# A change to a kernel

A Trainium2 kernel in raw Bass. Each change is traced through the code before it is run; then its result is given, and at the end why.

## The inputs

From the reference program:

~~~python
kernel_name = 'mk_early_fusion_embed_d1_tok_img768_r4_87c1d6'
~~~

The reference program's inputs, by name, type and shape:

~~~text
x: float32 [32, 3, 96, 96]
x_txt: int32 [32, 128]
L0_tok_ln1_g: float32 [768]
L0_tok_ln1_b: float32 [768]
L0_tok_W_lin: float32 [768, 192]
L0_tok_b_lin: float32 [192]
L0_tok_ln2_g: float32 [192]
L0_tok_ln2_b: float32 [192]
L0_tok_pos_embedding: float32 [1, 37, 192]
L0_tok_cls_token: float32 [1, 1, 192]
L0_txt_atom_configs: float32 [119, 28]
L0_txt_subshell_embeds: float32 [28, 192]
L0_txt_occupancy_embeds: float32 [28, 192]
L0_attn_w_qkv: float32 [192, 576]
L0_attn_w_out: float32 [192, 192]
L0_ffn_Ws: float32 [192, 8]
L0_ffn_bs: float32 [8]
L0_ffn_W1: float32 [8, 192, 768]
L0_ffn_b1: float32 [8, 768]
L0_ffn_W2: float32 [8, 768, 192]
L0_ffn_b2: float32 [8, 192]
~~~

## The kernel

This version passes the check below. Parts that the changes do not touch are left out, as marked.

~~~python
from contextlib import ExitStack
import math
import numpy as np
import concourse.bass as bass
from concourse import mybir
F32 = mybir.dt.float32
F16 = mybir.dt.float16
U8 = mybir.dt.uint8
BF16 = mybir.dt.bfloat16
I32 = mybir.dt.int32
ALU = mybir.AluOpType
ACT = mybir.ActivationFunctionType
AX = mybir.AxisListType
P = 128
# ... lines 15 to 23 left out
D = 192
# ... lines 25 to 27 left out
E, F = 8, 768
FC = F // P
T = B * S
OB = -(-HG * SK // 32)
CAP = (T + P + 31) // 32 * 32
# ... lines 33 to 39 left out
RS = 6
NT = T // P + E
NW = NT // RS + 1
WB = (E - 1).bit_length()
# ... lines 44 to 59 left out
K_ID, K_TRI, K_KLO, K_K2M, K_K2A, K_VALID, K_IDS, K_BASE, K_FIRST, K_TILE, K_PART, K_PADID, K_HALF = (
    0, 128, 256, 257, 258, 259, 261, 263, 271, 287, 287 + NT, 288 + NT, 289 + NT)
K_QM, K_IOTA = 291 + NT, 292 + NT
K_END = 292 + NT + NAT
def shape_constants():
# ... lines 65 to 76 left out
    k[:, K_BASE:K_BASE + E] = CAP * np.arange(E)
    k[:, K_FIRST:K_FIRST + 2 * E] = np.tile(E - np.arange(E), 2)
    k[:, K_TILE:K_TILE + NT] = np.arange(NT)
# ... lines 80 to 90 left out
class Turn:
    def __init__(self, c, r=None, n=1):
        self.c, self.r, self.n = c, r, n
    def plus(self, d):
        return Turn(self.c + d, self.r, self.n)
    def lin(self, a, k=0):
        return a * self.c + k if self.r is None else self.r * (a * self.n) + (a * self.c + k)
    def of(self, m):
        return self.c // m if self.r is None else self.r * (self.n // m) + self.c // m
    def slot(self, m):
        return self.c % m
    def exists(self, count):
        return self.r is not None or 0 <= self.c < count
class Event:
    def __init__(self, sem, per=1):
        self.sem, self.per = sem, per
    def wait(self, eng, item, k=None):
        if item.r is None and item.c < 0:
            return
        eng.wait_ge(self.sem, item.lin(self.per, self.per if k is None else k))
def build(nc, x, x_txt, ln1_g, ln1_b, W_lin, b_lin, ln2_g, ln2_b, pos, cls_tok, cfg, sub_e, occ_e,
          w_qkv, w_out, Ws, bs, W1, b1, W2, b2, consts, out):
    ctx = ExitStack()
    with ctx:
# ... lines 115 to 126 left out
        routed = nc.dram_tensor("routed", (E * CAP + P, ROW), F32, kind="Internal").ap()
# ... lines 128 to 185 left out
        reached = sb("reached", [1, NT, E])
        tl_f = sb("tl_f", [1, 2, NT])
        tl = sb("tl", [1, NT], I32)
        queue = sb("queue", [1, NW + 1, RS])
# ... lines 190 to 199 left out
        R = [sb(f"r{i}", [P, ROW]) for i in range(RS)]
        xe = [sb(f"xe{i}", [P, D]) for i in range(2)]
        xs = [sb(f"xs{i}", [P, 3 * P], F16) for i in range(2)]
# ... lines 203 to 373 left out
        r_in = [sem(f"r_in{i}") for i in range(RS)]
        e_norm, e_round, e_rest, e_T, e_hi, e_lo = (ev("e_norm"), ev("e_round"), ev("e_rest"), ev("e_T"), ev("e_hi"),
# ... lines 376 to 383 left out
        e_out = [sem(f"e_out{i}") for i in range(RS)]
# ... lines 385 to 395 left out
        def attend_steps(eng, step):
            def at(i):
                step(*(i.plus(-d) for d in range(TAIL + 1)))
            for i in range(B + TAIL):
                at(Turn(i))
        def expert_steps(eng, step):
            def at(i):
                step(i, i.plus(-1), i.plus(-2))
            for i in range(RS):
                at(Turn(i))
            with eng.Fori(1, NT // RS) as r:
                for u in range(RS):
                    at(Turn(u, r, RS))
            for i in range(NT // RS * RS, NT + 2):
                at(Turn(i))
        def expert_reader(eng):
            known = {}
            def expert_of(t, item):
                word = t.c // RS, t.r is None
                if word not in known:
                    known[word] = eng.value_load(words[0:1, t.c // RS:t.c // RS + 1] if t.r is None
                                                 else words[0:1, bass.ds(t.of(RS), 1)],
                                                 min_val=0, max_val=(1 << (WB * (RS + 1))) - 1)
                u = item.c - t.c // RS * RS + 2
# ... lines 420 to 423 left out
        def pad_tiles(eng, half):
            eng.wait_ge(pads_i, 1)
            eng.wait_ge(pool_setup, 1)
            for e in range(half * E // 2, (half + 1) * E // 2):
                row = eng.value_load(pad_i[0:1, e:e + 1], min_val=0, max_val=E * CAP - P)
                eng.dma_start(routed[bass.ds(row, P), :], padrow[:]).then_inc(pads_out[half], 16)
        def weight_piece(s):
            w = Turn(s.c // 2, s.r, s.n // 2)
            if s.r is None:
# ... lines 433 to 444 left out
        def _(sp):
# ... lines 446 to 489 left out
            def load_values(q):
                s = q.slot(XS)
                src = q.c if q.r is None else q.lin(1)
# ... lines 493 to 502 left out
                h_sum.wait(sp, q.plus(-XS))
                vd = V[s][:, 1].rearrange("p (g j) d -> p g (j d)", j=HJ)
                vs = vimg[src][:, 0:H * 32].rearrange("r (g n) -> r g n", g=HG)
                sp.dma_start(vd[0:NIMG, :, 64:P], vs[:, :, 64:P]).then_inc(v_in[s], 16)
                sp.dma_start(vd[64:64 + NIMG, :, 0:64], vs[:, :, 0:64]).then_inc(v_in[s], 16)
                sp.dma_start(ximg[s][:], vimg[src][:, H * 32:VW]).then_inc(v_in[s], 16)
                sp.dma_start(tok[s][:], txtd[src].broadcast_to([NAT, P])).then_inc(v_in[s], 16)
            sp.wait_ge(idx_step, 3)
            sp.dma_start(txtd.rearrange("i a n -> i (a n)"), txt_f[:]).then_inc(txt_out, 16)
            for done in (tile_k2, tile_q1, tile_ql):
                sp.wait_ge(done, 1)
            for i in range(XS):
                sp.dma_start(mv[i][:, :, 0:NAT], tabmv[:, :, 0:NAT]).then_inc(mv_ready, 16)
            sp.wait_ge(tile_v, 1)
            sp.dma_start(vimg[:, NPATCH:NIMG, 0:H * 32].rearrange("i a n -> a i n"),
                         vtab[NAT:NAT + 1].rearrange("p h d -> p (h d)").unsqueeze(1).broadcast_to([1, B, H * 32]))\
                .then_inc(cls_out, 16)
            sp.dma_start(vimg[:, NPATCH:NIMG, H * 32:VW].rearrange("i a n -> a i n"),
                         tab[NAT:NAT + 1, :].unsqueeze(1).broadcast_to([1, B, DE])).then_inc(cls_out, 16)
            sp.wait_ge(pool_zeroed, 4)
            sp.wait_ge(b2_round, 2)
            sp.wait_ge(b2_split, 1)
            for n, v in enumerate((b2h, b2l)):
                sp.dma_start(b2d[n], v[:]).then_inc(b2_put, 16)
            sp.wait_ge(b2_put, 32)
            sp.dma_start(b2x[0:2, :], b2d.rearrange("n e d -> n (e d)")).then_inc(b2_put, 16)
            for i in range(G):
                window_out(i)
            def load_w1(e):
                w1_split.wait(sp, e.plus(-1))
                for half in range(2):
                    k = e.c // 2 * 3 + (2 if e.slot(2) else half)
                    sp.dma_start(wstage1[64 * half:64 * half + 64, :],
                                 w1_thirds[k if e.r is None else e.r * (e.n // 2 * 3) + k]).then_inc(w1_in.sem, 16)
            def load_w2(e):
                w2_split.wait(sp, e.plus(-1))
                sp.dma_start(wstage2[:].rearrange("p (c d) -> p c d", d=D),
                             w2_pieces[:, bass.ds((e.c if e.r is None else e.lin(1)) * 3, 3), :]).then_inc(w2_in.sem, 16)
            sp.wait_ge(counted, 1)
            sp.wait_ge(small_read, 7)
            sp.dma_start(maskd.rearrange("i a b n -> i (a b n)"), mask[:]).then_inc(mask_out, 16)
            for n in range(XS):
                load(Turn(n))
            for i in range(G, NWIN):
                window_out(i)
            for w in range(G):
                sp.wait_ge(win_out[w], 32)
            sp.wait_ge(late_ready, 5)
            load_w1(Turn(0))
            def step(l, m, q, a, w, p, n, s):
                if l.exists(B) and l.c >= XS:
                    load(l)
                if q.exists(B):
                    load_values(q)
                if a.exists(B):
                    e, _, _ = weight_piece(a)
                    if a.slot(2) == 0:
                        load_w2(e)
                    elif e.plus(1).exists(B // 2):
                        load_w1(e.plus(1))
# ... lines 563 to 579 stand in the diff
        def _(pool):
            pool.memset(wo[:], 0.0).then_inc(pool_zeroed, 1)
            pool.memset(halfs[:], -0.5)
            pool.memset(wsc[:], -1.0 / D)
            pool.memset(mean_w[:], -1.0 / (2 * C * P))
            pool.memset(cfg2[:], 0.0)
            pool.memset(to_last[:], 0.0).then_inc(pool_zeroed, 1)
            pool.wait_ge(pool_zeroed, 2)
            pool.memset(to_last[:, NAT:NAT + 1], 1.0).then_inc(pool_zeroed, 1)
            pool.memset(two[:], 0.0)
            pool.memset(b2x[:], 0.0)
            pool.memset(ones[:], 1.0).then_inc(ones_ready, 1)
            pool.memset(vtab[:], 0.0)
            pool.memset(log_scale[:], math.log(W_SCALE))
            pool.memset(padrow[:], 0.0).then_inc(pool_zeroed, 1)
            pool.wait_ge(pool_zeroed, 4)
            pool.memset(two[0:2, :], 1.0)
            pool.memset(vtab[:, :, DH:DH + 1], 1.0)
            pool.wait_ge(con_in, 16)
            pool.tensor_copy(padrow[:, C_ID:C_ID + 1].bitcast(I32), con[:, K_PADID:K_PADID + 1])
            pool.tensor_copy(count[:], con[:, K_BASE:K_BASE + E])
            pool.tensor_copy(ids[:], con[:, K_IDS:K_IDS + 2])
            pool.wait_ge(values_zeroed, 1)
            for i in range(G):
                last = pool.memset(vt[i][:, 0:H * 32].rearrange("p (h d) -> p h d", d=32)[:, :, DH:DH + 1], 1.0)
            last.then_inc(pool_setup, 1)
            def patch_deviation(i):
                pool.wait_ge(patch_stats, i + 1)
                pool.tensor_scalar(vari[:, i:i + 1], mvi[:, i:i + 1, 1], EPS, None, ALU.add).then_inc(patch_rstd, 1)
                pool.wait_ge(patch_rstd, 2 * i + 1)
                pool.tensor_tensor(rstdi[:, i:i + 1], vari[:, i:i + 1], halfs[0:PR, 0:1], ALU.pow).then_inc(patch_rstd, 1)
            def deviations(i):
                parts = (((P - 8, 0, 1), (PR, 1, 2)) if i == 0 else ((PR, 0, 2),) if i < NWIN else ((PR, 0, 1),))
                pool.wait_ge(tile_mean, i + 1)
                if i < NWIN:
                    pool.wait_ge(y_square, i + 1)
                for n, a, b in parts:
                    last = pool.tensor_scalar(varp[0:n, i, a:b], mvp[0:n, i, 1 + a:1 + b], EPS, None, ALU.add)
                last.then_inc(dev_var, 1)
                pool.wait_ge(dev_var, i + 1)
                for n, a, b in parts:
                    last = pool.tensor_tensor(rstdp[0:n, i, a:b], varp[0:n, i, a:b], halfs[0:n, a:b], ALU.pow)
                last.then_inc(dev_rstd, 1)
            def place(i):
                h, w = divmod(i, G)
                pool.wait_ge(pos_ready, 1)
                pool.wait_ge(y_scaled, i + 1)
                pool.tensor_tensor(vt[w][:, VW - D:VW], vt[w][:, VW - D:VW], posr[:, w, :], ALU.add).then_inc(img_ready, 1)
            def tile_scale(t):
                n = tile_rows(t)
                less = tab[0:n, E:EN] if t == 0 else vt[(t - 1) % G][:, H * 32 + E:H * 32 + EN]
                pool.wait_ge(dev_rstd, t + 1)
                pool.tensor_scalar(less, mvp[0:n, t, 0:1], -1.0, None, ALU.mult)
                pool.tensor_scalar(stdp[0:n, t:t + 1], varp[0:n, t, 0:1], rstdp[0:n, t, 0:1], 1.0 / W_SCALE, ALU.mult,
                                   ALU.mult).then_inc(tile_std, 1)
            def tile_keys(t):
                n = tile_rows(t)
                if t == 0:
                    dk, k = tabmv[:, 0::3, :], kh[0][:, 0:HG * n].rearrange("p (g n) -> p g n", n=n)
                else:
# ... lines 640 to 654 left out
            for j in range(NWIN + 4):
# ... lines 656 to 676 left out
                    wv = wqk_lo[:].rearrange("p k q (h t d) -> p k q h t d", h=H, t=2)[:, :, 1, :, 0, :]
                    pool.tensor_copy(wvl_lo[:, :, 0:D].rearrange("p k (h d) -> p k h d", d=DH), wv).then_inc(w_ready, 1)
                if j == 2:
                    pool.wait_ge(b2_round, 2)
                    pool.tensor_tensor(b2l[:], b2s[:], b2h[:], ALU.subtract).then_inc(b2_split, 1)
                if j == 3:
                    for i in range(2):
                        pool.memset(mxa[i][:], 0.0)
                        pool.memset(mxb[i][:], 0.0)
                if j == 4:
                    for done in (tile_k1, tile_q1, tile_ql, tile_qm, tile_k2):
                        pool.wait_ge(done, 1)
                    pool.wait_ge(patch_w_ready, 1)
                    for h in range(2):
                        pool.tensor_copy(ptm[h][:, :, :, NPATCH], spread(tabmv[:, :, NAT].unsqueeze(1), 1, IH))
                        pool.tensor_copy(pts[h][:, :, :, NPATCH],
                                         spread(tabst[:].rearrange("p g x n -> p (g x) n")[:, :, NAT].unsqueeze(1), 1, IH))\
                            .then_inc(cls_put, 1)
            def step(l, m, q, a, w, p, n, s):
                if a.exists(B) and a.slot(2) == 1:
                    e, cols, _ = weight_piece(a)
                    w1_scaled.wait(pool, e)
                    pool.tensor_tensor(w1_lo[:, cols], wstage1[:], w1_hi[:, cols], ALU.subtract).then_inc(w1_split.sem, 1)
                if w.exists(B) and w.slot(2) == 1:
                    e, _, cols = weight_piece(w)
                    w2_scaled.wait(pool, e)
                    pool.tensor_tensor(w2_lo[:, cols], wstage2[:], w2_hi[:, cols], ALU.subtract).then_inc(w2_split.sem, 1)
                if n.exists(B):
                    c = n.slot(XS)
                    ln2_stats.wait(pool, n)
                    ln2_rstd.wait(pool, n.plus(-1))
                    apart(pool, pool_apart)
                    pool.tensor_scalar(var2[:], sum2[:], 1.0 / D, EPS, ALU.mult, ALU.add).then_inc(ln2_rstd.sem, 1)
                    ln2_rstd.wait(pool, n, 1)
                    pool.tensor_tensor(hrow[c][:, :, H_RSTD], var2[:], halfs[:, 0:2], ALU.pow).then_inc(ln2_rstd.sem, 1)
                if p.exists(B):
                    v = p.slot(2)
                    pool.wait_ge(v_in[p.slot(XS)], p.of(XS) * 64 + 64)
                    by_token.wait(pool, p.plus(-2))
                    apart(pool, pool_apart)
                    pool.tensor_scalar(hot[v][:], tok[p.slot(XS)][:], con[0:NAT, K_PART:K_PART + 1], None, ALU.is_equal)\
                        .then_inc(tok_hot.sem, 1)
                if s.exists(B):
                    c, d = s.slot(XS), s.slot(2)
                    id_put.wait(pool, s.plus(-1))
                    apart(pool, pool_apart)
                    pool.tensor_copy(hrow[c][:, :, H_ID].bitcast(I32), ids[:]).then_inc(id_put.sem, 1)
                    pool.tensor_scalar(ids[:], ids[:], float(S), None, ALU.add).then_inc(id_put.sem, 1)
                    id_put.wait(pool, s)
                    slots.wait(pool, s)
                    prob.wait(pool, s)
                    ln2_rstd.wait(pool, s)
                    row_text.wait(pool, s)
                    apart(pool, pool_apart)
                    pool.indirect_dma_start(routed, bass.IndirectOffsetOnAxis(slot_i[d][:, 0:1], 0),
                                            hrow[c][:, 0, E:], None).then_inc(scattered[c], 16)
                    pool.indirect_dma_start(routed, bass.IndirectOffsetOnAxis(slot_i[d][0:NIMG, 1:2], 0),
                                            hrow[c][0:NIMG, 1, E:], None).then_inc(scattered[c], 16)
                if w.exists(B):
                    o_hi.wait(pool, w)
# ... lines 737 to 749 stand in the diff
        @block.scalar
        def _(act):
            act.dma_start(cfg_s[:], cfg).then_inc(atom_in, 16)
            act.dma_start(emb[:, 0, :], sub_e).then_inc(atom_in, 16)
            act.dma_start(emb[:, 1, :], occ_e).then_inc(atom_in, 16)
            act.dma_start(txt[:], x_txt).then_inc(atom_in, 16)
            act.dma_start(clsp[0:1, :], cls_tok[0]).then_inc(cls_in, 16)
            act.dma_start(clsp[1:2, :], pos[0, 0:1, :]).then_inc(cls_in, 16)
            act.wait_ge(con_in, 16)
            for i in range(G):
                last = act.activation(vt[i][:, 0:H * 32], con[0:PR, 0:H * 32], ACT.Copy, scale=0.0)
            last.then_inc(values_zeroed, 1)
            act.wait_ge(small, 2)
            act.activation(txtT[:], bank[3][:, 256:256 + B], ACT.Copy)
            act.activation(tab[:, EN:DE], bank[3][0:NAT + 1, 0:D], ACT.Copy).then_inc(small_read, 1)
            act.wait_ge(qkv_in, 16)
            for k in range(2):
                for t in range(2):
                    last = act.activation(wdup[:, k, :, t, :], wqkv[:, k, :].rearrange("p (h d) -> p h d", d=DH), ACT.Copy,
                                          scale=QK_SCALE)
            last.then_inc(w_ready, 1)
            act.wait_ge(w_ready, 1)
            act.activation(wqk_hi[:], wdup[:].rearrange("p k (q n) t d -> p k q (n t d)", q=2), ACT.Copy).then_inc(w_ready, 1)
            def patch_window(i):
                h, w = divmod(i, G)
                if w == 0:
                    act.wait_ge(image_in[h], 16 * C)
                if i >= 2:
                    act.wait_ge(pe_patchT, i - 1)
                act.activation(xni[i % 2][:].rearrange("p c (r q) -> p c r q", q=PATCH),
                               xi[h][:].rearrange("p c (r w) -> p c r w", r=PATCH)[:, :, :, w * PATCH:(w + 1) * PATCH]
                               .rearrange("p c (f r) q -> p (c f) r q", f=2), ACT.Copy).then_inc(patch_cut, 1)
            def patch_turned(i):
                act.wait_ge(pe_patchT, i + 1)
                if i >= 2:
                    act.wait_ge(pe_patchY, i - 1)
                for c in range(2):
                    last = act.activation(xTi[i % 2][:, 3 * c:3 * c + 3, :],
                                          bank[5 + c][:, 0:3 * PR].rearrange("p (c n) -> p c n", c=3), ACT.Copy)
                last.then_inc(act_patchT, 1)
            def y_squares(i):
                act.wait_ge(patch_y, i + 1)
                act.activation(square[0:PR, i % 2, :], yi[i % 2][:], ACT.Square, scale=float(D) ** -0.5,
                               accum_out=mvp[0:PR, i, 2:3])\
                    .then_inc(y_square, 1)
            def tile_round(t):
                n = tile_rows(t)
                act.wait_ge(tile_T, t + 1)
                if t >= 2:
                    act.wait_ge(tile_V, t - 1)
                act.activation(xh[t % 2][:, :, 0:n], bank[1][0:DK, 0:2 * n].rearrange("p (k n) -> p k n", k=2),
                               ACT.Copy).then_inc(tile_hi, 1)
            def tile_firsts(t):
                n = tile_rows(t)
                act.wait_ge(tile_K, t + 1)
                if t >= 2:
                    act.wait_ge(tile_k1, t - 1)
                    act.wait_ge(tile_k2, t - 1)
                act.activation(kh[t % 2][:, 0:HG * n], bank[4][:, 0:HG * n], ACT.Copy).then_inc(tile_kh, 1)
# ... lines 809 to 862 left out
                if j < IT:
                    sc_b.wait(act, a, j + 1)
                    act.activation(pb[a.slot(2)][j][:], bank[5][:, 0:HG * SK], ACT.Exp,
                                   scale=float(D) ** -0.5 / QK_SCALE ** 2).then_inc(exp_b.sem, 1)
            def step(l, m, q, a, w, p, n, s):
                if a.exists(B):
                    exps(a, 0)
                if n.exists(B):
                    c = n.slot(XS)
                    ln2_rstd.wait(act, n.plus(-1), 1)
                    row_text.wait(act, n)
                    h_sum.wait(act, n)
                    for t in (1, 0):
                        act.activation(square[:, t, :], hrow[c][:, t, EN:DE], ACT.Square, bias=hrow[c][:, t, E:EN],
                                       accum_out=sum2[:, t:t + 1]).then_inc(ln2_stats.sem, 1)
                if a.exists(B):
                    exps(a, 1)
                    e, d1, d2 = weight_piece(a)
                    loaded, stage, hi, cols, scaled = ((w1_in, wstage1, w1_hi, d1, w1_scaled),
                                                       (w2_in, wstage2, w2_hi, d2, w2_scaled))[a.slot(2)]
                    loaded.wait(act, e)
                    act.activation(hi[:, cols], stage[:], ACT.Copy, scale=W_SCALE).then_inc(scaled.sem, 1)
                if q.exists(B):
                    sc_a.wait(act, q.plus(-2))
                    max_rows.wait(act, q)
                    act.activation(q2[q.slot(2)][:].rearrange("p g n -> p (g n)"), bank[2][:, 0:HG * SK], ACT.Copy)\
                        .then_inc(q_st2.sem, 1)
                if a.exists(B):
                    exps(a, 2)
                    scaled.wait(act, e, 1)
                    act.activation(stage[:], stage[:], ACT.Copy, scale=W_SCALE).then_inc(scaled.sem, 1)
                    exps(a, 3)
                    pv.wait(act, a.plus(-XS))
                    times = seen_now[a.slot(XS)][:, 0:1]
                    act.activation(V[a.slot(XS)][0:NAT, 0, :, 0:DH + 1], vtab[0:NAT, :, 0:DH + 1], ACT.Copy, scale=times)\
                        .then_inc(v_out.sem, 1)
                if n.exists(B):
                    prob.wait(act, n.plus(-1), 1)
                    onehot.wait(act, n, 4)
                    act.activation(lge[:], lgd[:], ACT.Exp, bias=log_scale[:, 0:1]).then_inc(lg_exp.sem, 1)
                if w.exists(B):
                    o_proj.wait(act, w.plus(-1))
                    o_norm.wait(act, w)
                    act.activation(oth[:], ot[:], ACT.Copy).then_inc(o_hi.sem, 1)
                if p.exists(B):
                    c = p.slot(XS)
                    if p.plus(-XS).exists(B):
                        act.wait_ge(scattered[c], p.plus(-XS).of(XS) * 32 + 32)
                    by_token.wait(act, p)
                    act.activation(hrow[c][:, 0, 0:DE], bank[3][:, 0:DE], ACT.Copy).then_inc(row_text.sem, 1)
            attend_steps(act, step)
            pad_tiles(act, 1)
            expert_of = expert_reader(act)
            def round_rows(n):
                e_norm.wait(act, n)
                e_T.wait(act, n.plus(-2))
                act.activation(xs[n.slot(2)][:, 0:D], xe[n.slot(2)][:], ACT.Copy).then_inc(e_round.sem, 1)
            def estep(t, h, y):
                if t.exists(NT):
                    e_T.wait(act, t)
# ... lines 923 to 930 stand in the diff
                    e_hl.wait(act, h.plus(-2))
                    for c in range(2):
                        e_h.wait(act, h, c + 1)
                        for m in range(3):
                            fc = 3 * c + m
                            last = act.activation(hf[s][:, fc, :], bank[2 + 2 * s + c][:, m * P:(m + 1) * P], ACT.Gelu,
                                                  bias=b1T[:, bass.ds(ex * FC + fc, 1)], scale=1.0 / W_SCALE)
                        last.then_inc(e_gelu.sem, 1)
# ... lines 939 to 946 stand in the diff
            def stats_of_patches(i):
                h, w = divmod(i, G)
                if w == 0:
                    dve.wait_ge(image_in[h], 16 * C)
                for c in range(C):
                    last = dve.bn_stats(sti[:, i, c, :],
                                        xi[h][:, c, :].rearrange("p (r w) -> p r w", r=PATCH)[:, :, w * PATCH:(w + 1) * PATCH])
                last.then_inc(patch_bn, 1)
                dve.wait_ge(patch_bn, i + 1)
                dve.bn_aggr(mvi[:, i, :], sti[:, i, :, :]).then_inc(patch_stats, 1)
            def y_out(i):
                dve.wait_ge(patch_rstd, 2 * i + 2)
                if i >= 2:
                    dve.wait_ge(y_square, i - 1)
                dve.wait_ge(pe_patchY, i + 1)
                dve.scalar_tensor_tensor(out=yi[i % 2][:], in0=bank[0][0:PR, 0:D], scalar=rstdi[:, i:i + 1],
                                         in1=bias_all[0:PR, :], op0=ALU.mult, op1=ALU.add).then_inc(patch_y, 1)
            def y_scale(i):
                h, w = divmod(i, G)
                if h:
                    dve.wait_ge(win_out[w], 16)
                dve.wait_ge(place_in, 16 * 3)
                dve.wait_ge(dev_rstd, i + 1)
                dve.scalar_tensor_tensor(out=vt[w][:, VW - D:VW], in0=yi[i % 2][:], scalar=rstdp[0:PR, i, 1:2],
                                         in1=g2_all[0:PR, :], op0=ALU.mult, op1=ALU.mult).then_inc(y_scaled, 1)
            def tile_moments(t):
                n = tile_rows(t)
                if t == 0:
                    dve.wait_ge(small_read, 2)
                else:
                    dve.wait_ge(img_ready, t)
                dve.bn_stats(stp[0:n, t, :], tile_x(t)).then_inc(tile_bn, 1)
                dve.wait_ge(tile_bn, t + 1)
                dve.bn_aggr(mvp[0:n, t, 0:2], stp[0:n, t, :]).then_inc(tile_mean, 1)
            def tile_normal(t):
                n = tile_rows(t)
                if t >= 2:
                    dve.wait_ge(tile_T, t - 1)
                dve.wait_ge(dev_rstd, t + 1)
                dve.tensor_scalar(xnp[t % 2][0:n, :], tile_x(t), mvp[0:n, t, 0:1], rstdp[0:n, t, 0:1], ALU.subtract,
                                  ALU.mult).then_inc(tile_norm, 1)
            def tile_rest(t):
                n = tile_rows(t)
                if t >= 2:
                    dve.wait_ge(tile_V, t - 1)
                dve.wait_ge(tile_hi, t + 1)
                dve.tensor_tensor(xl[t % 2][:, :, 0:n], bank[1][0:DK, 0:2 * n].rearrange("p (k n) -> p k n", k=2),
                                  xh[t % 2][:, :, 0:n], ALU.subtract).then_inc(tile_lo, 1)
            def tile_first_keys(t):
                n = tile_rows(t)
                k, ps = kh[t % 2][:, 0:HG * n], bank[4][:, 0:HG * n]
                if t == 0:
                    d1 = tabst[:, :, 0, :]
                    k, ps = (x.rearrange("p (g n) -> p g n", n=n) for x in (k, ps))
                else:
                    h, w = divmod(t - 1, G)
                    d1 = win_cols(pts[h], 0, 2, w)
                    k, ps = (x.rearrange("p (m n) -> p m n", n=G) for x in (k, ps))
                dve.wait_ge(tile_kh, t + 1)
                dve.scalar_tensor_tensor(out=d1, in0=k, scalar=con[:, K_KLO:K_KLO + 1], in1=ps, op0=ALU.mult,
                                         op1=ALU.add).then_inc(tile_k1, 1)
            def tile_query_rest(t):
# ... lines 1009 to 1016 left out
                dve.tensor_tensor(dl, ps, q, ALU.subtract).then_inc(tile_ql, 1)
# ... lines 1018 to 1030 left out
            def early_maxima(m, turn):
                if turn < IT:
                    take_max_img(Turn(m), turn)
                take_max_text(Turn(m), turn)
# ... lines 1035 to 1058 left out
            dve.tensor_tensor(wvl_lo[:, :, D:D + E], ws[:], wvl_hi[:, :, D:D + E], ALU.subtract).then_inc(router, 1)
# ... lines 1060 to 1079 left out
            for j in range(NWIN + 4):
# ... lines 1081 to 1113 left out
                if j == 0:
                    dve.wait_ge(w_ready, 2)
                    dve.tensor_tensor(wqk_lo[:], wdup[:].rearrange("p k (q n) t d -> p k q (n t d)", q=2), wqk_hi[:],
                                      ALU.subtract).then_inc(w_ready, 1)
# ... lines 1118 to 1125 left out
                if j == 3:
                    dve.wait_ge(late_ready, 2)
                    dve.tensor_tensor(wo_lo[:, :, EN:DE], wo[:, :, EN:DE], wo_hi[:, :, EN:DE], ALU.subtract).then_inc(late_ready, 1)
# ... lines 1129 to 1140 left out
                if j == 7:
                    dve.wait_ge(late_ready, 5)
                    dve.tensor_tensor(wo_lo[:, :, 0:EN], wo[:, :, 0:EN], wo_hi[:, :, 0:EN], ALU.subtract).then_inc(late_ready, 1)
# ... lines 1144 to 1148 left out
            def step(l, m, q, a, w, p, n, s):
# ... lines 1150 to 1203 left out
                if n.exists(B):
# ... lines 1205 to 1208 left out
                    dve.tensor_tensor(lgd[:], lg[:], spread(lgm[:].unsqueeze(2), 2, E), ALU.subtract).then_inc(onehot.sem, 1)
# ... lines 1210 to 1218 left out
                    c = n.slot(XS)
                    onehot.wait(dve, n, 4)
                    dve.scalar_tensor_tensor(out=first[:], in0=lgd[:], scalar=0.0,
                                             in1=con[:, K_FIRST:K_FIRST + 2 * E].rearrange("p (t e) -> p t e", t=2),
                                             op0=ALU.is_equal, op1=ALU.mult).then_inc(onehot.sem, 1)
                    onehot.wait(dve, n, 5)
                    dve.tensor_reduce(firstm[:], first[:], AX.X, ALU.max).then_inc(onehot.sem, 1)
                    prob.wait(dve, n.plus(-1))
                    lg_exp.wait(dve, n)
                    dve.tensor_reduce(esum[:], lge[:], AX.X, ALU.add).then_inc(prob.sem, 1)
                    onehot.wait(dve, n, 6)
                    dve.scalar_tensor_tensor(out=oh[:], in0=first[:], scalar=1.0, in1=spread(firstm[:].unsqueeze(2), 2, E),
                                             op0=ALU.mult, op1=ALU.is_equal).then_inc(onehot.sem, 1)
                    onehot.wait(dve, n, 7)
                    dve.scalar_tensor_tensor(out=ohb[:], in0=oh[:], scalar=1.0,
                                             in1=spread(con[:, K_VALID:K_VALID + 2].unsqueeze(2), 2, E),
                                             op0=ALU.mult, op1=ALU.mult).then_inc(onehot.sem, 1)
                    prob.wait(dve, n, 1)
                    dve.reciprocal(hrow[c][:, :, H_PROB], esum[:]).then_inc(prob.sem, 1)
            attend_steps(dve, step)
            last_b = Turn(B - 1)
            slots.wait(dve, last_b)
            dve.tensor_copy(pad_i[:], count[0:1, :]).then_inc(pads_i, 1)
            chain = [0]
            def link(ins):
                chain[0] += 1
                ins.then_inc(list_step, 1)
                dve.wait_ge(list_step, chain[0])
            link(dve.tensor_tensor(cnt_f[:], count[0:1, :], con[0:1, K_BASE:K_BASE + E], ALU.subtract))
            link(dve.tensor_scalar(cnt_i[:], cnt_f[:], float(P - 1), None, ALU.add))
            link(dve.tensor_scalar(cnt_i[:], cnt_i[:], P.bit_length() - 1, None, ALU.logical_shift_right))
            link(dve.tensor_copy(ntile[:], cnt_i[:]))
            link(dve.tensor_scalar(skip[:], ntile[:], -float(P), float(CAP), ALU.mult, ALU.add))
            link(dve.tensor_copy(cum[:, 0, :], ntile[:]))
            for n, d in enumerate((1, 2, 4)):
                link(dve.tensor_copy(cum[:, n + 1, 0:d], cum[:, n, 0:d]))
                link(dve.tensor_tensor(cum[:, n + 1, d:E], cum[:, n, d:E], cum[:, n, 0:E - d], ALU.add))
            tile_no = con[0:1, K_TILE:K_TILE + NT]
            link(dve.tensor_tensor(reached[:], spread(tile_no.unsqueeze(2), 2, E), spread(cum[:, 3, :].unsqueeze(1), 1, NT),
                                   ALU.is_ge))
            link(dve.tensor_reduce(tl_f[:, 1, :], reached[:], AX.X, ALU.add))
            link(dve.tensor_tensor(reached[:], reached[:], spread(skip[:].unsqueeze(1), 1, NT), ALU.mult))
            link(dve.tensor_reduce(tl_f[:, 0, :], reached[:], AX.X, ALU.add))
            link(dve.scalar_tensor_tensor(out=tl_f[:, 0, :], in0=tile_no, scalar=float(P), in1=tl_f[:, 0, :],
                                          op0=ALU.mult, op1=ALU.add))
            link(dve.tensor_scalar(tl_f[:, 0, :], tl_f[:, 0, :], float(E * CAP), None, ALU.min))
            link(dve.tensor_scalar(tl_f[:, 1, :], tl_f[:, 1, :], float(E - 1), None, ALU.min))
            dve.tensor_copy(tl[:], tl_f[:, 0, :]).then_inc(tiles, 1)
            link(dve.memset(queue[:], 0.0))
            link(dve.tensor_copy(queue[:].rearrange("a r u -> a (r u)")[:, 2:2 + NT], tl_f[:, 1, :]))
            link(dve.tensor_copy(words_f[:], queue[:, 0:NW, 0]))
            for u in range(1, RS + 1):
                link(dve.scalar_tensor_tensor(out=words_f[:], in0=queue[:, u // RS:u // RS + NW, u % RS],
                                              scalar=float(1 << (WB * u)), in1=words_f[:], op0=ALU.mult, op1=ALU.add))
            dve.tensor_copy(words[:], words_f[:]).then_inc(words_ready, 1)
            def normalize(n):
                s = n.slot(RS)
                dve.wait_ge(r_in[s], n.of(RS) * 16 + 16)
                e_round.wait(dve, n.plus(-2))
# ... lines 1278 to 1296 stand in the diff
                        e_gelu.wait(dve, h, c + 1)
                        e_y.wait(dve, h.plus(-2))
                        m = slice(3 * c, 3 * c + 3)
                        if c == 0:
# ... lines 1301 to 1306 stand in the diff
                    s = y.slot(RS)
                    e_y.wait(dve, y)
                    o = y.plus(-3)
                    if o.exists(NT):
                        dve.wait_ge(e_out[o.slot(RS)], o.of(RS) * 16 + 16)
                    dve.scalar_tensor_tensor(out=res[y.slot(3)][:], in0=bank[6 + y.slot(2)][:, 0:D],
# ... lines 1313 to 1319 stand in the diff
            pe.wait_ge(con_in, 16)
            pe.wait_ge(ws_in, 16)
            pe.wait_ge(pool_zeroed, 2)
            for k in range(2):
                pe.matmul(bank[3][0:DK, 448:448 + E], spread(halfs[0:DK, 0:1], 1, DK), ws[:, k, :],
                          start=(k == 0), stop=(k == 1))
            pe.wait_ge(table_step, 1)
            for t in range(2):
                last = pe.transpose(bank[3][0:32, t * (NAT + 1):(t + 1) * (NAT + 1)], cfg2[:, t, :],
                                    ident[0:NAT + 1, 0:NAT + 1])
            last.then_inc(small, 1)
            pe.wait_ge(small_read, 1)
            pe.wait_ge(router, 1)
            pe.wait_ge(idx_step, 3)
            pe.wait_ge(cls_in, 32)
            pe.wait_ge(pool_zeroed, 3)
            pe.transpose(bank[3][:, 256:256 + B], txt_f[:], ident[0:B, 0:B])
            for t in range(2):
                pe.matmul(bank[3][0:NAT + 1, 0:D], cfgT[0:NCFG, t, :], emb[:, t, :], start=(t == 0), stop=False)
            pe.matmul(bank[3][0:NAT + 1, 0:D], to_last[:], clsp[:], start=False, stop=True).then_inc(small, 1)
            pe.wait_ge(small_read, 2)
            pe.wait_ge(patch_w_in, 16 * 4)
            for n in range(2 * C):
                pe.matmul(bank[3][:, 0:D], spread(b1v[:, n // C, n % C:n % C + 1], 1, P), wl[:, n // C, n % C, :],
                          start=(n == 0), stop=(n == 2 * C - 1))
            pe.wait_ge(w_step, 3)
            for n in range(2 * C):
                last = pe.matmul(bank[3][:, D:2 * D], mean_w[:], wlg[:, n, :], start=(n == 0), stop=(n == 2 * C - 1))
            last.then_inc(small, 1)
            def patch_transpose(i):
                pe.wait_ge(act_patchT, i)
                pe.wait_ge(patch_cut, i + 1)
                for c in range(2 * C):
                    last = pe.transpose(bank[5 + c // 3][:, c % 3 * PR:(c % 3 + 1) * PR], xni[i % 2][:, c, :],
                                        ident[0:PR, 0:PR])
                last.then_inc(pe_patchT, 1)
            def patch_embed(k):
                if k == 0:
                    pe.wait_ge(patch_w_ready, 1)
                pe.wait_ge(act_patchT, k + 1)
                pe.wait_ge(patch_y, k)
                for c in range(2 * C):
                    last = pe.matmul(bank[0][0:PR, 0:D], xTi[k % 2][:, c, :], wlg[:, c % 2 * C + c // 2, :],
                                     start=(c == 0), stop=(c == 2 * C - 1))
                last.then_inc(pe_patchY, 1)
            def tile_transpose(t):
                n = tile_rows(t)
                pe.wait_ge(tile_lo, t)
                pe.wait_ge(tile_norm, t + 1)
                for k in range(2):
                    last = pe.transpose(bank[1][0:DK, k * n:(k + 1) * n], xnp[t % 2][0:n, k * DK:(k + 1) * DK],
                                        ident[0:n, 0:n])
                last.then_inc(tile_T, 1)
            def tile_project(t):
                n, s = tile_rows(t), t % 2
                if t == 0:
                    pe.wait_ge(w_ready, 3)
                pe.wait_ge(tile_lo, t + 1)
                for which, dst, done, read in ((1, bank[4], tile_K, (tile_kh, tile_k1)),
                                               (0, bank[7], tile_Q, (tile_q1, tile_ql))):
# ... lines 1380 to 1498 left out
            def early_turns(j, place):
                for m, turn in EARLY_TURNS.get((j, place), ()):
# ... lines 1501 to 1506 left out
                    scores(Turn(-1), Turn(m), turn, True)
# ... lines 1508 to 1598 left out
            w1_split.wait(pe, Turn(B // 2 - 1))
            w2_split.wait(pe, Turn(B // 2 - 1))
            pe.wait_ge(words_ready, 1)
            pe.wait_ge(b2_put, 48)
            slots.wait(pe, Turn(B - 1))
            o_norm.wait(pe, Turn(B - 1))
# ... lines 1605 to 1614 left out
            def estep(t, h, y):
                if t.exists(NT):
                    e_rest.wait(pe, t)
                    e_hi.wait(pe, t.plus(-1))
                    e_lo.wait(pe, t.plus(-1))
                    for k in range(3):
                        last = pe.matmul(bank[k // 2][:, k % 2 * P:(k % 2 + 1) * P], xs[t.slot(2)][:, k * P:(k + 1) * P], ident_h[:],
                                         start=True, stop=True)
                    last.then_inc(e_T.sem, 1)
                if h.exists(NT):
# ... lines 1625 to 1642 left out
                if y.exists(NT):
# ... lines 1644 to 1679 left out
~~~

## The check

Each version is built for the chip and then run in the instruction-level simulator with its race detector on. The run must end, and the outputs must be finite and agree with the reference within bounds. A version can fail by a data race, a semaphore race, a deadlock, NaN or inf, wrong values, a read of memory that it has not written, or a refusal by the build. The simulator fills memory that was never written with NaN and refuses most reads of bytes that still belong to an earlier tile.

## Change 1, to the kernel above

~~~diff
--- before.py
+++ after.py
@@ -563,17 +563,17 @@
             attend_steps(sp, step)
             pad_tiles(sp, 0)
             def estep(t, h, y):
-                if t.exists(NT):
+                if t.exists(NT + 1):
                     if t.r is None and t.c == 0:
                         for i in range(XS):
                             sp.wait_ge(scattered[i], 32 * (B // XS))
                         for i, n in enumerate((E // 2, E // 2, 1)):
                             sp.wait_ge(pads_out[i], 16 * n)
                         sp.wait_ge(tiles, 1)
-                    if t.plus(-RS).exists(NT):
+                    if t.plus(-RS).exists(NT + 1):
                         sp.wait_ge(e_out[t.slot(RS)], t.plus(-RS).of(RS) * 16 + 16)
                     row = sp.value_load(tl[0:1, bass.ds(t.lin(1), 1)] if t.r is not None
-                                        else tl[0:1, t.c:t.c + 1], min_val=0, max_val=E * CAP)
+                                        else tl[0:1, min(t.c, NT - 1):min(t.c, NT - 1) + 1], min_val=0, max_val=E * CAP)
                     sp.dma_start(R[t.slot(RS)][:], routed[bass.ds(row, P), :]).then_inc(r_in[t.slot(RS)], 16)
             expert_steps(sp, estep)
         @block.gpsimd
@@ -737,13 +737,22 @@
                     pool.tensor_tensor(otl[:], ot[:], oth[:], ALU.subtract).then_inc(o_lo.sem, 1)
             attend_steps(pool, step)
             pool.dma_start(routed[E * CAP:E * CAP + P, :], padrow[:]).then_inc(pads_out[2], 16)
+            def rest_of_rows(n):
+                s = n.slot(2)
+                e_round.wait(pool, n)
+                pool.tensor_tensor(xs[s][:, D:2 * P], xe[s][:, P:D], xs[s][:, P:D], ALU.subtract)
+                pool.tensor_tensor(xs[s][:, 2 * P:], xe[s][:, 0:P], xs[s][:, 0:P], ALU.subtract).then_inc(e_rest.sem, 1)
             def estep(t, h, y):
+                if t.plus(1).exists(NT):
+                    rest_of_rows(t.plus(2))
                 if y.exists(NT):
                     e_res.wait(pool, y)
                     s = y.slot(RS)
                     apart(pool, pool_apart)
                     pool.indirect_dma_start(out, bass.IndirectOffsetOnAxis(R[s][:, R_ID:R_ID + 1].bitcast(I32), 0),
                                             res[y.slot(3)][:], None, bounds_check=T - 1, oob_is_err=False).then_inc(e_out[s], 16)
+            rest_of_rows(Turn(0))
+            rest_of_rows(Turn(1))
             expert_steps(pool, estep)
             for s in range(RS):
                 pool.wait_ge(e_out[s], 16 * ((NT - s + RS - 1) // RS))
@@ -923,8 +932,6 @@
                     e_h.wait(act, t.plus(-2))
                     act.activation(xeh[t.slot(2)][:], bank[0][:, 0:2 * P].rearrange("p (k n) -> p k n", k=2),
                                    ACT.Copy).then_inc(e_hi.sem, 1)
-                if t.plus(1).exists(NT):
-                    round_rows(t.plus(1))
                 if h.exists(NT):
                     s = h.slot(2)
                     ex = expert_of(t, h)
@@ -939,8 +946,11 @@
                     e_gelu.wait(act, h)
                     e_y.wait(act, h.plus(-2))
                     act.activation(hh[s][:, 3:, :], hf[s][:, 3:, :], ACT.Copy).then_inc(e_hh2.sem, 1)
+                if t.plus(1).exists(NT):
+                    round_rows(t.plus(2))
             act.wait_ge(words_ready, 1)
             round_rows(Turn(0))
+            round_rows(Turn(1))
             expert_steps(act, estep)
         @block.vector
         def _(dve):
@@ -1278,19 +1288,13 @@
                 e_rest.wait(dve, n.plus(-2))
                 dve.tensor_scalar(xe[n.slot(2)][:], R[s][:, R_X:R_X + D], R[s][:, 0:1],
                                   R[s][:, R_RSTD:R_RSTD + 1], ALU.add, ALU.mult).then_inc(e_norm.sem, 1)
-            def rest_of_rows(n):
-                s = n.slot(2)
-                e_round.wait(dve, n)
-                dve.tensor_tensor(xs[s][:, D:2 * P], xe[s][:, P:D], xs[s][:, P:D], ALU.subtract)
-                dve.tensor_tensor(xs[s][:, 2 * P:], xe[s][:, 0:P], xs[s][:, 0:P], ALU.subtract).then_inc(e_rest.sem, 1)
             def estep(t, h, y):
                 if t.exists(NT):
                     e_T.wait(dve, t)
                     e_h.wait(dve, t.plus(-2))
                     dve.tensor_copy(xel[t.slot(2)][:], bank[1][:, 0:P]).then_inc(e_lo.sem, 1)
-                if t.plus(1).exists(NT):
-                    normalize(t.plus(1))
-                    rest_of_rows(t.plus(1))
+                if t.r is None and t.c == 0:
+                    normalize(t.plus(2))
                 if h.exists(NT):
                     s = h.slot(2)
                     for c in range(2):
@@ -1301,6 +1305,8 @@
                             dve.tensor_copy(hh[s][:, m, :], hf[s][:, m, :]).then_inc(e_hh.sem, 1)
                             e_hh.wait(dve, h)
                         else:
+                            if t.plus(1).exists(NT):
+                                normalize(t.plus(2))
                             e_hh2.wait(dve, h)
                         dve.tensor_tensor(hl[s][:, m, :], hf[s][:, m, :], hh[s][:, m, :], ALU.subtract).then_inc(e_hl.sem, 1)
                 if y.exists(NT):
@@ -1313,7 +1319,7 @@
                                              scalar=R[s][:, R_PROB:R_PROB + 1], in1=R[s][:, R_X:R_X + D],
                                              op0=ALU.mult, op1=ALU.add).then_inc(e_res.sem, 1)
             normalize(Turn(0))
-            rest_of_rows(Turn(0))
+            normalize(Turn(1))
             expert_steps(dve, estep)
         @block.tensor
         def _(pe):
~~~

### Trace

1. The hunks in order.
 - SP `estep`: loads run to `exists(NT + 1)`, touching `R`, `r_in`, `e_out` and the index into `tl`, now clamped to NT-1.
 - Pool: gains `rest_of_rows` (`xs`, `xe`, `e_round`, `e_rest`), called for 0 and 1 first, then for t+2 ahead of the scatter.
 - ACT, top of `estep`: `round_rows(t.plus(1))` goes.
 - ACT, end of `estep`: `round_rows(t.plus(2))` comes, plus `round_rows(Turn(1))` at the start.
 - DVE: `rest_of_rows` goes. `normalize(t.plus(2))` is placed at t=0, and otherwise in the h block at c==1 before `e_hh2.wait`.
 - DVE start: `normalize(Turn(1))` replaces the rest.

2. Counts. Do loads, norms, rounds and rests agree?
 - DVE does 0 and 1, then 2 at static t=0, then t+2 whenever `t.plus(1).exists(NT)`. The last is t=NT-2, giving n=NT, so NT+1 in all.
 - In t=0 the h block is absent (h=-1). In a loop trip with u=0, `t.r is None` is false, so only the h-block call fires. No tile is done twice.
 - ACT and Pool use the same condition with their two opening calls: 0..NT.
 - SP loads 0..NT; at turn NT+1 `exists(NT + 1)` is false.
 All four sets match.

3. Does the loop overrun? Inside `Fori`, `exists` is always true. The last loop turn is t=NT//6*6-1, which handles t+2=NT//6*6+1. With NT%6=1 this is NT, which the extra load supplies. With NT%6=0 it would be NT+1, never loaded. The old code would then have called `normalize(NT)` with no load behind it and hung, and it passes, so NT%6 is not 0. In the tail the static test agrees with the loop.

4. Turn arithmetic for c=5, plus 2: c=7. `slot(6)`=1, `slot(2)`=1, `of(6)`=r+1, and the `lin` wait value is 6r+8. Tile 6r+7 is the right one, and the `r_in[1]` wait is (r+1)*16+16, its (r+2)th load. Correct.

5. `value_load` at t=NT: `min(t.c, NT - 1)` reads the last `tl` word. The loop index is at most NT//6*6-1, inside NT. The row is capped at E*CAP and `routed` has E*CAP+P rows, so the access stays in bounds. The data are those of tile NT-1, which the passing code already normalizes. Tile NT is never transposed (`t.exists(NT)` on PE) and never scattered, so no output sees it.

6. Slot reuse of `R`. Load n waits `e_out` for n-6, which follows `e_res.wait(pool, y)`. The DVE's normalize of n-6 precedes that `e_res` on its own strict FIFO. For n=NT the wait names tile NT-6, a scatter that exists. For `r_in[s]`, the 16 of load n+6 cannot begin until `e_out(n)`, after DVE passed its wait for load n. One DMA is in flight per semaphore, so partial increments cannot mix.

7. `xe` reuse. `normalize(n)` waits `e_round.wait(dve, n.plus(-2))` and `e_rest.wait(dve, n.plus(-2))`, now the ACT and Pool readers of that slot. Does `e_rest` cover the first Pool subtract, which carries no increment? Each Q7 core takes its share in order, and the second instruction completes only when all eight cores are done, so the first is finished too. The two subtracts do not feed one another: the first writes columns 192..255, the second 256..383, and their reads end at column 191.

8. `xs` reuse. PE reads `xs[t%2]` for tile t. `round_rows(n)` waits `e_T(n-2)`, and Pool waits `e_round(n)`, so its writes inherit that order. Pool's read of `xe` inherits `e_norm(n)` through ACT. PE waits `e_rest(t)`, which implies ACT's columns 0..191 as well.

9. Legality on Pool. The operands are SBUF, fp32 minus F16, over P partitions with no PSUM. The same mix already stands in `pool.tensor_tensor(w1_lo..., wstage1, w1_hi, subtract)`. `apart` is defined in left-out lines; the scatter still has its call directly before it. Port sharing with the DVE costs time only.

10. Startup for deadlock.
 - SP loads 0 and 1 freely. DVE normalizes 0 and 1 (negative items skip).
 - ACT rounds 0 and 1, Pool rests 0 and 1, PE transposes 0.
 - DVE turn 0: `e_T(0)`, `e_lo`, then normalize(2), which needs `e_round(0)` and `e_rest(0)`, both given.
 - ACT turn 0: `e_hi`, then round(2) on `e_norm(2)` and `e_T(0)`. Pool rest(2).
 Nothing waits backward.

11. Middle turn t. DVE at c==1 waits `r_in(t+2)`, which needs `e_out(t-4)`, scattered in Pool turn t-2. That turn first does rest(t), fed by round(t) of ACT turn t-2 and norm(t) of DVE turn t-2; `e_res(t-4)` follows there in DVE turn t-2. All are earlier turns. ACT posts both gelus and `e_hh2` before round(t+2), so none of these is behind DVE's norm(t+2). ACT's `e_hl.wait(act, h.plus(-2))` names an older turn.
 Turn NT-2 handles n=NT, needing `e_out(NT-6)` and `e_T(NT-2)`; both come. The final Pool waits count only NT scatters.

12. Orders lost with the moves. PE's `e_rest(t)` once implied that DVE had ended turn t-2, including `e_res(t-4)`, whose read frees `bank[6 + y%2]` for PE's y=t-2. Now norm(t) sits before that read, so the implication is gone. PE's y lines are left out, so whether an `e_res` wait stands there is undecided. Printed neighbours name their buffer waits explicitly (`e_hi`, `e_lo`, `e_hl`, `e_y`). For the gelu banks, round(t) still follows ACT's gelus for h=t-3, as before. DVE's own `xel` write has explicit `e_T` and `e_h` waits.

13. Weighing. No printed line yields a cycle, a miscount or an unordered access. The riskiest new access is Pool's write of `xs[:, D:]` two tiles ahead, closed by `e_round.wait(pool, n)` behind ACT's `e_T.wait(act, n.plus(-2))`. The remaining doubt is the unseen PE wait on banks 6 and 7. The forecast is a pass.

Verdict before the run: it passes the check (chance of passing: 83 in 100).

### Result

The version passed the check. It also gave the right result on a Trainium2 chip.

## Why change 1 passed

A near version deadlocked:

~~~text
DeadlockException: Deadlock detected!
simulate(): machine quiescent with 5 timeline(s) still parked — deadlock:
  The program has branches, so an instruction said to be still to come may never run.
  Core 0: DVE is stuck at I-7350 (EventSemaphore, just before kernel.py:1289): r_in4 (Sem233) is 128 and must be >= 144. Everything found on this core that adds to it has run; SP I-834 (DMACopy, kernel.py:577) is the last in program order.
  Core 0: ACT is stuck at I-16756 (EventSemaphore, just after kernel.py:948): barrier_Pool_Activation_PE_DVE_SP_release (Sem97) is 0 and must be >= 1. PL I-16765 (EventSemaphore) would add 4, but comes 9 instructions after I-2268, where PL is stuck.
[cut]
~~~

From that version to this one:

~~~diff
--- before.py
+++ after.py
@@ -1294,5 +1294,5 @@
                     e_h.wait(dve, t.plus(-2))
                     dve.tensor_copy(xel[t.slot(2)][:], bank[1][:, 0:P]).then_inc(e_lo.sem, 1)
-                if not h.exists(NT):
+                if t.r is None and t.c == 0:
                     normalize(t.plus(2))
                 if h.exists(NT):
~~~

The easiest place to break was the count of normalizations against the count of loads. The code decides it: a wait on `r_in` can pass only if SP issues that load. SP loads turns 0 to NT through `t.exists(NT + 1)`. The DVE normalizes 0 and 1 at the start. `if t.r is None and t.c == 0:` adds 2, and `if t.plus(1).exists(NT):` in the h block adds t+2 up to t=NT-2, ending at NT.

The near version used `if not h.exists(NT):`. That is true at t=0, where h=-1, but also at t=NT+1, where h=NT, so it calls `normalize(NT+3)`. The message fits. A need of 144 on `r_in4` means `of(RS)`=8, hence tile 8*6+4=52, so NT=49. SP loads tiles 0 to 49, of which 4, 10, ..., 46 use slot 4: eight loads, 128. Everything that adds had run. ACT at the barrier is likely only waiting for the others to arrive there.

With NT=49 the loop ends at t=47 and asks for tile 49, the one extra load. Its index is held by `min(t.c, NT - 1)`, and no later stage transposes or scatters it.

The trace in hindsight. The forecast was right. Step 2 decided it: it matched loads, norms, rounds and rests at 0..NT, and showed that the t=0 call fires once. Step 3 found that the loop's last request is tile NT when NT%6=1, which the message's figures give (NT=49). Step 12 rested on left-out PE lines for banks 6 and 7. The simulator pass shows no race or wrong value there, and the chip run gave the right result; neither shows which unseen line orders it.

To carry over. When a pipelined stage is moved to a longer lead, list the items it requests in prologue, loop and tail against the loads issued. Test a guard meant for the first turn on the drain turns as well, since a negated `exists` is true at both ends.
